# Order of the Vector engine's preamble work: the first score step and the first group's output-weight split in a hand-synchronised attention plus gated low-rank FFN kernel

A Trainium2 kernel in raw Bass, reviewed for correctness before it was run.

## The reference

~~~python
import numpy as np
import jax
import jax.numpy as jnp
def _softmax(x, axis=-1):
    return jax.nn.softmax(x, axis=axis)
def _gelu(x):
    return jax.nn.gelu(x, approximate=True)
def _silu(x):
    return jax.nn.silu(x)
def _sigmoid(x):
    return jax.nn.sigmoid(x)
def _layernorm(x, axis=-1, eps=1e-05):
    m = jnp.mean(x, axis=axis, keepdims=True)
    v = jnp.var(x, axis=axis, keepdims=True)
    return (x - m) / jnp.sqrt(v + eps)
def _scatter_add(tgt, idx, src, axis=0):
    return tgt.at[idx].add(src)
def _segment_sum(src, seg, n):
    return jax.ops.segment_sum(src, seg, n)
kernel_name = 'mk_prb_d1_jaxref_r8_d83dfd'
def setup_inputs(seed: int=0):
    np.random.seed(seed)
    _w = jnp.asarray
    def _L0_attn_setup():
        import jax, jax.numpy as jnp
        import numpy as np
        H = 32
        G = 8
        D = 128
        HID = 512
        THETA = 10000.0
        def _rope(x, pos):
            half = D // 2
            inv_freq = 1.0 / THETA ** (jnp.arange(0, half, dtype=jnp.float32) / half)
            ang = pos[:, None].astype(jnp.float32) * inv_freq[None, :]
            cos = jnp.cos(ang)[None, None]
            sin = jnp.sin(ang)[None, None]
            x1, x2 = (x[..., :half], x[..., half:])
            return jnp.concatenate([x1 * cos - x2 * sin, x1 * sin + x2 * cos], axis=-1)
        key = jax.random.key(seed)
        ks = jax.random.split(key, 9)
        s = 0.02
        return {'hidden_states': jax.random.normal(ks[0], (1, 256, HID), jnp.float32), 'Wq': jax.random.normal(ks[1], (HID, H * D), jnp.float32) * s, 'bq': jnp.zeros((H * D,), jnp.float32), 'Wk': jax.random.normal(ks[2], (HID, G * D), jnp.float32) * s, 'bk': jnp.zeros((G * D,), jnp.float32), 'Wv': jax.random.normal(ks[3], (HID, G * D), jnp.float32) * s, 'bv': jnp.zeros((G * D,), jnp.float32), 'Wo': jax.random.normal(ks[4], (H * D, HID), jnp.float32) * s, 'bo': jnp.zeros((HID,), jnp.float32)}
    _L0_attn_in = _L0_attn_setup()
    def _L0_ffn_setup():
        import jax, jax.numpy as jnp
        import numpy as np
        ALPHA = 32
        R = 16
        SCALING = ALPHA / R
        key = jax.random.key(seed)
        k1, k2, k3, k4 = jax.random.split(key, 4)
        B_, S, D = (4, 256, 512)
        H, r, O = (8, R, 512)
        x = jax.random.normal(k1, (B_, S, D), dtype=jnp.float32)
        A = jax.random.normal(k2, (H, r, D), dtype=jnp.float32) * 0.02
        Bm = jax.random.normal(k3, (H, O, r), dtype=jnp.float32) * 0.02
        Wr = jax.random.normal(k4, (H, D), dtype=jnp.float32) * 0.02
        br = jnp.zeros((H,), dtype=jnp.float32)
        return {'x': x, 'A': A, 'B': Bm, 'Wr': Wr, 'br': br}
    _L0_ffn_in = _L0_ffn_setup()
    _d = {'L0_attn_hidden_states': _L0_attn_in['hidden_states'], 'L0_attn_Wq': _L0_attn_in['Wq'], 'L0_attn_bq': _L0_attn_in['bq'], 'L0_attn_Wk': _L0_attn_in['Wk'], 'L0_attn_bk': _L0_attn_in['bk'], 'L0_attn_Wv': _L0_attn_in['Wv'], 'L0_attn_bv': _L0_attn_in['bv'], 'L0_attn_Wo': _L0_attn_in['Wo'], 'L0_attn_bo': _L0_attn_in['bo'], 'L0_ffn_A': _L0_ffn_in['A'], 'L0_ffn_B': _L0_ffn_in['B'], 'L0_ffn_Wr': _L0_ffn_in['Wr'], 'L0_ffn_br': _L0_ffn_in['br']}
    _x0 = _d['L0_attn_hidden_states']
    _d['L0_attn_hidden_states'] = jax.random.normal(jax.random.fold_in(jax.random.key(seed), 1), (1, 1024, 512), dtype=_x0.dtype)
    del _x0
    return _d
def reference(L0_attn_hidden_states, L0_attn_Wq, L0_attn_bq, L0_attn_Wk, L0_attn_bk, L0_attn_Wv, L0_attn_bv, L0_attn_Wo, L0_attn_bo, L0_ffn_A, L0_ffn_B, L0_ffn_Wr, L0_ffn_br):
    def _L0_attn_ref(hidden_states, Wq, bq, Wk, bk, Wv, bv, Wo, bo):
        import jax, jax.numpy as jnp
        import numpy as np
        H = 32
        G = 8
        D = 128
        HID = 512
        THETA = 10000.0
        def _rope(x, pos):
            half = D // 2
            inv_freq = 1.0 / THETA ** (jnp.arange(0, half, dtype=jnp.float32) / half)
            ang = pos[:, None].astype(jnp.float32) * inv_freq[None, :]
            cos = jnp.cos(ang)[None, None]
            sin = jnp.sin(ang)[None, None]
            x1, x2 = (x[..., :half], x[..., half:])
            return jnp.concatenate([x1 * cos - x2 * sin, x1 * sin + x2 * cos], axis=-1)
        B, S, _ = hidden_states.shape
        R = H // G
        q = hidden_states @ Wq + bq
        k = hidden_states @ Wk + bk
        v = hidden_states @ Wv + bv
        q = q.reshape(B, S, H, D).transpose(0, 2, 1, 3)
        k = k.reshape(B, S, G, D).transpose(0, 2, 1, 3)
        v = v.reshape(B, S, G, D).transpose(0, 2, 1, 3)
        pos = jnp.arange(S)
        q = _rope(q, pos)
        k = _rope(k, pos)
        qg = q.reshape(B, G, R, S, D)
        scores = jnp.einsum('bgrsd,bgtd->bgrst', qg, k) / jnp.sqrt(jnp.float32(D))
        causal = jnp.tril(jnp.ones((S, S), dtype=bool))
        scores = jnp.where(causal[None, None, None], scores, jnp.finfo(scores.dtype).min)
        probs = jax.nn.softmax(scores, axis=-1)
        ctx = jnp.einsum('bgrst,bgtd->bgrsd', probs, v)
        ctx = ctx.reshape(B, H, S, D).transpose(0, 2, 1, 3).reshape(B, S, H * D)
        return ctx @ Wo + bo
    def _L0_ffn_ref(x, A, B, Wr, br):
        import jax, jax.numpy as jnp
        import numpy as np
        ALPHA = 32
        R = 16
        SCALING = ALPHA / R
        H = A.shape[0]
        router_logits = jnp.einsum('bsd,hd->bsh', x, Wr) + br
        scores = H * jax.nn.softmax(router_logits, axis=-1)
        low = jnp.einsum('bsd,hrd->bshr', x, A)
        out = jnp.einsum('bshr,hor,bsh->bso', low, B, scores)
        return SCALING * out
    x = L0_attn_hidden_states
    xn = _layernorm(x, axis=-1)
    x = x + _L0_attn_ref(xn, L0_attn_Wq, L0_attn_bq, L0_attn_Wk, L0_attn_bk, L0_attn_Wv, L0_attn_bv, L0_attn_Wo, L0_attn_bo) + _L0_ffn_ref(xn, L0_ffn_A, L0_ffn_B, L0_ffn_Wr, L0_ffn_br)
    return x
_drawn_inputs = setup_inputs
def setup_inputs(seed=0):
    import zlib
    import numpy as np
    out = dict(_drawn_inputs(seed))
    spreads = {'L0_attn_bq': (0.0, 0.8),
     'L0_attn_bk': (0.0, 0.8),
     'L0_attn_bv': (0.0, 0.1),
     'L0_attn_bo': (0.0, 0.1),
     'L0_ffn_br': (0.0, 0.1)}
    factors = {'L0_attn_Wq': 6.127, 'L0_attn_Wk': 5.973}
    for name, (base, spread) in spreads.items():
        noise = np.random.default_rng([zlib.crc32(name.encode()), seed]).standard_normal(out[name].shape)
        drawn = base * np.exp(spread * noise) if base else spread * noise
        out[name] = jnp.asarray(drawn.astype(out[name].dtype))
    for name, factor in factors.items():
        out[name] = (out[name] * factor).astype(out[name].dtype)
    return out
~~~

## The kernel before

This version deadlocked:

~~~text
DeadlockException: Deadlock detected!
simulate(): machine quiescent with 20 timeline(s) still parked — deadlock:
  core 0 I-1000: parked on DeviceAcquire { device: Engine { engine: Activation, component: WAIT_STAGE }, role: OTHER, parts: DeviceParts { mask: 65535, mode: 0 } }
  core 0 I-2629: parked on SemWait { wait: SyncWait { sync_type: semaphore, id: 111, ant_name: Some("wo_loaded0"), wait_mode: sem_ge_imm, wait_value: Some(32), wait_reg: None }, receive_overhead_ns: 7 }
  core 0 I-2631: parked on DeviceAcquire { device: Engine { engine: DVE, component: WAIT_STAGE }, role: OTHER, parts: DeviceParts { mask: 65535, mode: 0 } }
  core 0 I-2633: parked on DeviceAcquire { device: Engine { engine: DVE, component: WAIT_STAGE }, role: OTHER, parts: DeviceParts { mask: 65535, mode: 0 } }
  core 0 I-2635: parked on DeviceAcquire { device: Engine { engine: DVE, component: WAIT_STAGE }, role: OTHER, parts: DeviceParts { mask: 65535, mode: 0 } }
  core 0 I-2637: parked on DeviceAcquire { device: Engine { engine: DVE, component: WAIT_STAGE }, role: OTHER, parts: DeviceParts { mask: 65535, mode: 0 } }
  core 0 I-2639: parked on DeviceAcquire { device: Engine { engine: DVE, component: WAIT_STAGE }, role: OTHER, parts: DeviceParts { mask: 65535, mode: 0 } }
  core 0 I-2641: parked on DeviceAcquire { device: Engine { engine: DVE, component: WAIT_STAGE }, role: OTHER, parts: DeviceParts { mask: 65535, mode: 0 } }
[cut]
~~~

~~~python
from contextlib import ExitStack
import numpy as np
import concourse.bass as bass
from concourse import mybir
F32 = mybir.dt.float32
F32R = mybir.dt.float32r
BF16 = mybir.dt.bfloat16
ALU = mybir.AluOpType
ACT = mybir.ActivationFunctionType
AX = mybir.AxisListType
P = 128
S, HID = 1024, 512
H, G, D = 32, 8, 128
R = H // G
E, RANK = 8, 16
ER = E * RANK
KT = HID // P
NT = S // P
HALF = S // 2
BLOCKS = NT * (NT + 1) // 2
EPS = 1e-5
SCALE = float(D) ** -0.5
FFN_SCALE = 2.0 * E
MASKED = -1e30
UNITS = 2 + R
K_UNIT, V_UNIT, Q_UNIT = 0, 1, 2
PAIR = 2
PASSES = G // PAIR
STEPS = PAIR * NT
PT_SLOTS = 3
PRE_TURNS = NT + 1
SCORE_JOB = {0: (1, K_UNIT), 1: (1, Q_UNIT), 2: (1, Q_UNIT + 1), 3: (1, Q_UNIT + 3),
             4: (0, K_UNIT), 5: (0, Q_UNIT), 6: (0, Q_UNIT + 1), 7: (0, Q_UNIT + 3)}
ATTEND_JOB = {0: (1, V_UNIT), 2: (1, Q_UNIT + 2), 4: (0, V_UNIT), 6: (0, Q_UNIT + 2)}
V_TURN_STEPS = (1, 5)
SPLIT_UNITS = {1: (0, 1), 2: (2, 3), 3: (4, 5)}
SPLIT_WO = {4: 0, 5: 1, 6: 2, 7: 3}
def job_of(table, ls):
    gl, i = divmod(ls, NT)
    if i not in table:
        return None
    c, unit = table[i]
    return gl + (c == 0), c, unit
def job_index(it, gl, c, unit):
    return it * (2 * UNITS * PAIR) + 2 * UNITS * gl + UNITS * c + unit
def rope_index(it, gl, c, unit):
    return it * (2 * (UNITS - 1) * PAIR) + 2 * (UNITS - 1) * gl + (UNITS - 1) * c + max(0, unit - 1)
def v_index(it, gl, c):
    return it * (2 * PAIR) + 2 * gl + c
def turn_local(ls, t, final):
    gl, i = divmod(ls, NT)
    in_final = final and gl == PAIR - 1
    return gl * (BLOCKS + 2) + i * (i + 1) // 2 + t + (i >= 1) + (i >= 5 and not in_final)
def block_local(ls, t):
    gl, i = divmod(ls, NT)
    return gl * BLOCKS + i * (i + 1) // 2 + t
def half_slot(gl, c):
    return 2 if c else gl % 2
def build(nc, x, wq, wk, wv, wo, biases, bo, cos_t, sin_t, aw, b_t, br, out):
    x_v = x.rearrange("a (n p) d -> p (a n) d", p=P)
    out_v = out.rearrange("a (n p) d -> p (a n) d", p=P)
    w_v = {K_UNIT: wk.rearrange("(k p) n -> p k n", p=P),
           V_UNIT: wv.rearrange("(k p) n -> p k n", p=P),
           Q_UNIT: wq.rearrange("(k p) n -> p k n", p=P)}
    aw_v = aw.rearrange("(k p) n -> p k n", p=P)
    with ExitStack() as ctx:
        def sb(name, shape, dt=F32):
            return ctx.enter_context(nc.sbuf_tensor(name, shape, dt))
        def ps(name, shape):
            return ctx.enter_context(nc.psum_tensor(name, shape, F32))
        def sem(name):
            return ctx.enter_context(nc.semaphore(name))
        xT_hi = sb("xT_hi", [P, KT, S], F32R)
        xT_lo = sb("xT_lo", [P, KT, S], F32R)
        kT_hi = sb("kT_hi", [P, 3, HALF], F32R)
        kT_lo = sb("kT_lo", [P, 3, HALF], F32R)
        v_hi = sb("v_hi", [P, 3, HALF // P, D], F32R)
        v_lo = sb("v_lo", [P, 3, HALF // P, D], F32R)
        qT_hi = sb("qT_hi", [P, R, S], F32R)
        qT_lo = sb("qT_lo", [P, R, S], F32R)
        w_hi = sb("w_hi", [P, UNITS, KT, D], F32R)
        w_lo = sb("w_lo", [P, UNITS, KT, D], F32R)
        wo_hi = sb("wo_hi", [P, 2, R, HID], F32R)
        wo_lo = sb("wo_lo", [P, 2, R, HID], F32R)
        w_stage = sb("w_stage", [P, 2, KT, D])
        wo_stage = sb("wo_stage", [P, 2, HID])
        cos_sb = sb("cos_sb", [P, S])
        sin_sb = sb("sin_sb", [P, S])
        acc = sb("acc", [P, NT, HID])
        probs = sb("probs", [P, R, S])
        pT_hi = sb("pT_hi", [P, PT_SLOTS, R * P], F32R)
        pT_lo = sb("pT_lo", [P, PT_SLOTS, R * P], F32R)
        rot = sb("rot", [P, 2, HALF])
        straight = sb("straight", [P, 2, HALF])
        vT = sb("vT", [P, HALF])
        ctx_hi = sb("ctx_hi", [P, R * P], F32R)
        ctx_lo = sb("ctx_lo", [P, R * P], F32R)
        bias_all = sb("bias_all", [P, G, UNITS])
        bias_now = sb("bias_now", [P, 2, UNITS])
        ident = sb("ident", [P, P])
        ident_b = sb("ident_b", [P, P], BF16)
        mask_b = sb("mask_b", [P, P], BF16)
        neg_max = sb("neg_max", [P, R])
        exp_bias = sb("exp_bias", [P, R])
        row_sum = sb("row_sum", [P, R])
        row_inv = sb("row_inv", [P, R])
        stats = sb("stats", [P, NT, 6])
        mean_var = sb("mean_var", [P, NT, 2])
        std = sb("std", [P, NT])
        rstd = sb("rstd", [P, NT])
        logits = sb("logits", [P, NT, E])
        br_sb = sb("br_sb", [P, E])
        gate_neg = sb("gate_neg", [P, NT])
        gate_sum = sb("gate_sum", [P, NT])
        gate_inv = sb("gate_inv", [P, NT])
        xn = probs[:, 0, :].rearrange("p (b d) -> p b d", b=2)
        xT_f = probs[:, 1, :].rearrange("p (b k t) -> p b k t", b=2, k=KT)
        aw_sb = probs[:, 2, 0:KT * (ER + E)].rearrange("p (k n) -> p k n", k=KT)
        lowT = probs[:, 2, KT * (ER + E):KT * (ER + E) + 2 * P].rearrange("p (b t) -> p b t", b=2)
        bt_sb = probs[:, 3, 0:HID]
        bo_sb = probs[:, 3, HID:2 * HID]
        low = wo_stage[:, :, :].rearrange("p b (n e) -> p (b n) e", e=ER)
        score_ps = [ps("score0", [P, S]), ps("score1", [P, S])]
        turn_ps = [ps("turn0", [P, HID]), ps("turn1", [P, HID])]
        ctx_ps = ps("ctx", [P, HID])
        proj_ps = ps("proj", [P, HALF])
        x_loaded = [sem("x_loaded0"), sem("x_loaded1")]
        aw_loaded, bias_loaded, br_loaded = sem("aw_loaded"), sem("bias_loaded"), sem("br_loaded")
        cos_loaded, sin_loaded = sem("cos_loaded"), sem("sin_loaded")
        bt_loaded, bo_loaded = sem("bt_loaded"), sem("bo_loaded")
        w_loaded = [sem("w_loaded0"), sem("w_loaded1")]
        wo_loaded = [sem("wo_loaded0"), sem("wo_loaded1")]
        out_stored = sem("out_stored")
        turned = sem("turned")
        scored = sem("scored")
        projected = sem("projected")
        block_summed = sem("block_summed")
        out_projected = sem("out_projected")
        gated_in = sem("gated_in")
        low_turned = sem("low_turned")
        ffn_out = sem("ffn_out")
        turn_hi = sem("turn_hi")
        exps = sem("exps")
        v_taken = sem("v_taken")
        swapped = sem("swapped")
        ctx_hi_done = sem("ctx_hi_done")
        std_done = sem("std_done")
        xT_f_done = sem("xT_f_done")
        gate_exp = sem("gate_exp")
        lowT_done = sem("lowT_done")
        turn_lo = sem("turn_lo")
        max_done = sem("max_done")
        bias_done = sem("bias_done")
        inv_done = sem("inv_done")
        probs_done = sem("probs_done")
        cos_done = sem("cos_done")
        ctx_lo_done = sem("ctx_lo_done")
        acc_added = sem("acc_added")
        ln_step = sem("ln_step")
        xn_done = sem("xn_done")
        low_read = sem("low_read")
        gate_step = sem("gate_step")
        const_step = sem("const_step")
        consts_done = sem("consts_done")
        w_hi_done, w_split = sem("w_hi_done"), sem("w_split")
        wo_hi_done, wo_split = sem("wo_hi_done"), sem("wo_split")
        biases_set = sem("biases_set")
        bo_added = sem("bo_added")
        sin_done, rope_summed, rope_hi = sem("sin_done"), sem("rope_summed"), sem("rope_hi")
        roped = sem("roped")
        block = ctx.enter_context(nc.Block())
        def split_dst(gl, c, unit):
            if unit == K_UNIT:
                return kT_hi[:, half_slot(gl, c), :], kT_lo[:, half_slot(gl, c), :]
            h = unit - Q_UNIT
            return qT_hi[:, h, c * HALF:(c + 1) * HALF], qT_lo[:, h, c * HALF:(c + 1) * HALF]
        @block.sync
        def _(sp):
            def load_unit(g, u):
                view = w_v[min(u, Q_UNIT)]
                col = g * (R * D) + (u - Q_UNIT) * D if u >= Q_UNIT else g * D
                sp.dma_start(w_stage[:, u % 2], view[:, :, bass.ds(col, D)]).then_inc(w_loaded[u % 2], 16)
            def load_wo(g, h):
                sp.dma_start(wo_stage[:, h % 2, :], wo[bass.ds(g * (R * D) + h * D, D), :])\
                    .then_inc(wo_loaded[h % 2], 16)
            for c in range(2):
                sp.dma_start(acc[:, c * NT // 2:(c + 1) * NT // 2, :],
                             x_v[:, c * NT // 2:(c + 1) * NT // 2, :]).then_inc(x_loaded[c], 16)
            for u in range(UNITS):
                if u >= 2:
                    sp.wait_ge(w_split, u - 1)
                load_unit(0, u)
            for h in range(R):
                if h < 2:
                    sp.wait_ge(low_turned, NT)
                else:
                    sp.wait_ge(wo_split, h - 1)
                load_wo(0, h)
            def one_pass(it, final):
                for gl in range(PAIR):
                    if final and gl == PAIR - 1:
                        break
                    for u in range(UNITS):
                        sp.wait_ge(w_split, it * (UNITS * PAIR) + UNITS * (gl + 1) + u - 1)
                        load_unit(it * PAIR + gl + 1, u)
                    for h in range(R):
                        sp.wait_ge(wo_split, it * (R * PAIR) + R * (gl + 1) + h - 1)
                        load_wo(it * PAIR + gl + 1, h)
            with sp.Fori(0, PASSES - 1) as it:
                one_pass(it, False)
            one_pass(PASSES - 1, True)
            for i in range(NT):
                sp.wait_ge(acc_added, NT + (G - 1) * NT + i + 1)
                sp.dma_start(out_v[:, i, :], acc[:, i, :]).then_inc(out_stored, 16)
            sp.wait_ge(out_stored, 16 * NT)
        @block.gpsimd
        def _(pool):
            def split_unit(it, gl, u):
                n = it * (UNITS * PAIR) + UNITS * gl + u
                pool.wait_ge(w_hi_done, n + 1)
                pool.tensor_tensor(w_lo[:, u], w_stage[:, u % 2], w_hi[:, u].bitcast(F32),
                                   ALU.subtract).then_inc(w_split, 1)
            def split_wo(it, gl, h):
                n = it * (R * PAIR) + R * gl + h
                pool.wait_ge(wo_hi_done, n + 1)
                pool.tensor_tensor(wo_lo[:, gl % 2, h, :], wo_stage[:, h % 2, :],
                                   wo_hi[:, gl % 2, h, :].bitcast(F32), ALU.subtract).then_inc(wo_split, 1)
            def rope(it, gl, c, unit):
                n = rope_index(it, gl, c, unit)
                b = rope_index(0, gl, c, unit) % 2
                hi, lo = split_dst(gl, c, unit)
                pool.wait_ge(swapped, (n + 1) * 2)
                pool.tensor_tensor(rot[:, b], rot[:, b], sin_sb[:, c * HALF:(c + 1) * HALF],
                                   ALU.mult).then_inc(sin_done, 1)
                pool.wait_ge(sin_done, n + 1)
                pool.wait_ge(cos_done, n + 1)
                pool.tensor_tensor(hi, straight[:, b], rot[:, b], ALU.add).then_inc(rope_hi, 1)
                pool.wait_ge(rope_hi, n + 1)
                pool.tensor_tensor(straight[:, b], straight[:, b], rot[:, b], ALU.add).then_inc(rope_summed, 1)
                pool.wait_ge(rope_summed, n + 1)
                pool.tensor_tensor(lo, straight[:, b], hi.bitcast(F32), ALU.subtract).then_inc(roped, 1)
            def set_biases(g, slot):
                pool.tensor_copy(bias_now[:, slot:slot + 1, :], bias_all[:, bass.ds(g, 1), :]).then_inc(biases_set, 1)
            pool.memset(ident[:], 0.0).then_inc(const_step, 1)
            pool.memset(ident_b[:], 0.0).then_inc(const_step, 1)
            pool.memset(mask_b[:], 0.0).then_inc(const_step, 1)
            pool.wait_ge(const_step, 3)
            for tile in (ident, ident_b):
                pool.affine_select(out=tile[:], in_=tile[:], compare_op=ALU.not_equal, fill=1.0, base=0,
                                   pattern=[[-1, P]], channel_multiplier=1).then_inc(consts_done, 1)
            pool.affine_select(out=mask_b[:], in_=mask_b[:], compare_op=ALU.is_ge, fill=MASKED, base=0,
                               pattern=[[-1, P]], channel_multiplier=1).then_inc(consts_done, 1)
            pool.wait_ge(bias_loaded, 16)
            set_biases(0, 0)
            for u in range(4):
                split_unit(0, 0, u)
            pool.wait_ge(bo_loaded, 16)
            def add_bo(n):
                pool.wait_ge(xn_done, n + 1)
                pool.tensor_tensor(acc[:, n, :], acc[:, n, :], bo_sb, ALU.add).then_inc(bo_added, 1)
            for n in range(4):
                add_bo(n)
            for u in range(4, UNITS):
                split_unit(0, 0, u)
            for n in range(4, NT):
                add_bo(n)
            pool.wait_ge(sin_loaded, 16)
            for u in (K_UNIT, *range(Q_UNIT, UNITS)):
                rope(0, 0, 0, u)
            rope(0, *job_of(SCORE_JOB, 0))
            for h in range(R):
                split_wo(0, 0, h)
            def one_pass(it, final):
                for ls in range(STEPS):
                    gl, i = divmod(ls, NT)
                    in_final = final and gl == PAIR - 1
                    job = job_of(ATTEND_JOB, ls)
                    if job and job[2] != V_UNIT and not (in_final and job[1] == 0):
                        rope(it, *job)
                    if not in_final:
                        for u in SPLIT_UNITS.get(i, ()):
                            split_unit(it, gl + 1, u)
                        if i == 1:
                            set_biases(it * PAIR + gl + 1, (gl + 1) % 2)
                        if i in SPLIT_WO:
                            split_wo(it, gl + 1, SPLIT_WO[i])
                    if final and ls == STEPS - 1:
                        break
                    job = job_of(SCORE_JOB, ls + 1)
                    if not (final and job[0] >= PAIR):
                        rope(it, *job)
            with pool.Fori(0, PASSES - 1) as it:
                one_pass(it, False)
            one_pass(PASSES - 1, True)
        @block.scalar
        def _(act):
            def take_job(it, gl, c, unit):
                act.wait_ge(projected, job_index(it, gl, c, unit) + 1)
                bias = bias_now[:, gl % 2, unit:unit + 1]
                if unit == V_UNIT:
                    act.activation(vT[:, :], proj_ps[:, :], ACT.Identity, bias=bias).then_inc(v_taken, 1)
                    return
                n = rope_index(it, gl, c, unit)
                b = rope_index(0, gl, c, unit) % 2
                if not (isinstance(n, int) and n < 2):
                    act.wait_ge(rope_summed, n - 1)
                m = D // 2
                act.activation(rot[0:m, b, :], proj_ps[m:D, :], ACT.Identity, bias=bias[m:D]).then_inc(swapped, 1)
                act.activation(rot[m:D, b, :], proj_ps[0:m, :], ACT.Identity, bias=bias[0:m]).then_inc(swapped, 1)
            def exp_head(it, ls, h):
                n = it * (STEPS * R) + ls * R + h
                w = (ls % NT + 1) * P
                act.wait_ge(bias_done, n + 1)
                act.activation(probs[:, h, 0:w], score_ps[h % 2][:, 0:w], ACT.Exp, bias=exp_bias[:, h:h + 1],
                               scale=SCALE, accum_out=row_sum[:, h:h + 1]).then_inc(exps, 1)
            def v_turn_hi(it, ls, final):
                u = turn_local(ls, 0, final) - 1
                gl, i = divmod(ls, NT)
                slot = half_slot(gl + (i == 5), i == 1)
                act.wait_ge(turned, it * (PAIR * (BLOCKS + 2)) + PRE_TURNS + u + 1)
                act.activation(v_hi[:, slot].rearrange("p b d -> p (b d)"), turn_ps[(PRE_TURNS + u) % 2][:, :],
                               ACT.Copy).then_inc(turn_hi, 1)
            act.dma_start(aw_sb, aw_v).then_inc(aw_loaded, 16)
            act.dma_start(bias_all[:], biases).then_inc(bias_loaded, 16)
            act.dma_start(br_sb[:], br.partition_broadcast(P)).then_inc(br_loaded, 16)
            act.dma_start(cos_sb[:], cos_t).then_inc(cos_loaded, 16)
            act.dma_start(sin_sb[:], sin_t).then_inc(sin_loaded, 16)
            act.dma_start(bo_sb, bo.partition_broadcast(P)).then_inc(bo_loaded, 16)
            act.dma_start(bt_sb, b_t).then_inc(bt_loaded, 16)
            act.wait_ge(ln_step, 2)
            act.activation(std[:], std[:], ACT.Sqrt).then_inc(std_done, 1)
            for n in range(NT):
                act.wait_ge(turned, n + 1)
                if n >= 2:
                    act.wait_ge(gated_in, n - 1)
                src = turn_ps[n % 2][:, :].rearrange("p (k t) -> p k t", k=KT)
                act.activation(xT_f[:, n % 2], src, ACT.Copy).then_inc(xT_f_done, 1)
                act.activation(xT_hi[:, :, n * P:(n + 1) * P], src, ACT.Copy).then_inc(turn_hi, 1)
            act.wait_ge(gate_step, 3)
            act.activation(logits[:], logits[:], ACT.Exp).then_inc(gate_exp, 1)
            def take_lowT(n):
                act.wait_ge(low_turned, n + 1)
                if n >= 2:
                    act.wait_ge(ffn_out, n - 1)
                act.activation(lowT[:, n % 2], score_ps[n % 2][:, HID:HID + P], ACT.Copy).then_inc(lowT_done, 1)
            act.wait_ge(biases_set, 1)
            for u in range(UNITS):
                take_job(0, 0, 0, u)
                take_lowT(u)
            act.wait_ge(turned, NT + 1)
            act.activation(v_hi[:, 0].rearrange("p b d -> p (b d)"), turn_ps[NT % 2][:, :],
                           ACT.Copy).then_inc(turn_hi, 1)
            for n in range(UNITS, NT):
                take_lowT(n)
            exp_head(0, 0, 0)
            exp_head(0, 0, 1)
            take_job(0, *job_of(SCORE_JOB, 0))
            exp_head(0, 0, 2)
            exp_head(0, 0, 3)
            def one_pass(it, final):
                for ls in range(STEPS):
                    gl, i = divmod(ls, NT)
                    in_final = final and gl == PAIR - 1
                    if i in V_TURN_STEPS and not (in_final and i == 5):
                        v_turn_hi(it, ls, final)
                    for t in range(i + 1):
                        u, p = turn_local(ls, t, final), block_local(ls, t)
                        act.wait_ge(turned, it * (PAIR * (BLOCKS + 2)) + PRE_TURNS + u + 1)
                        act.wait_ge(block_summed, it * (PAIR * BLOCKS) + p + 1)
                        act.activation(pT_hi[:, p % PT_SLOTS, :], turn_ps[(PRE_TURNS + u) % 2][:, :],
                                       ACT.Copy).then_inc(turn_hi, 1)
                        if t == min(i, 1):
                            job = job_of(ATTEND_JOB, ls)
                            if job and not (in_final and job[1] == 0):
                                if job[2] == V_UNIT:
                                    act.wait_ge(biases_set, it * PAIR + job[0] + 1)
                                take_job(it, *job)
                    act.wait_ge(block_summed, it * (PAIR * BLOCKS) + block_local(ls, i) + 1 + PT_SLOTS)
                    act.activation(ctx_hi[:], ctx_ps[:, :], ACT.Copy).then_inc(ctx_hi_done, 1)
                    if final and ls == STEPS - 1:
                        break
                    exp_head(it, ls + 1, 0)
                    exp_head(it, ls + 1, 1)
                    job = job_of(SCORE_JOB, ls + 1)
                    if not (final and job[0] >= PAIR):
                        if job[2] == K_UNIT:
                            act.wait_ge(biases_set, it * PAIR + job[0] + 1)
                        take_job(it, *job)
                    exp_head(it, ls + 1, 2)
                    exp_head(it, ls + 1, 3)
            with act.Fori(0, PASSES - 1) as it:
                one_pass(it, False)
            one_pass(PASSES - 1, True)
        @block.vector
        def _(dve):
            def lo_part(out_lo, src_ps, hi):
                return dve.tensor_tensor(out_lo, src_ps, hi.bitcast(F32), ALU.subtract)
            def times_cos(it, gl, c, unit):
                n = rope_index(it, gl, c, unit)
                b = rope_index(0, gl, c, unit) % 2
                dve.wait_ge(swapped, (n + 1) * 2)
                if not (isinstance(n, int) and n < 2):
                    dve.wait_ge(roped, n - 1)
                dve.scalar_tensor_tensor(straight[:, b], proj_ps[:, :], bias_now[:, gl % 2, unit:unit + 1],
                                         cos_sb[:, c * HALF:(c + 1) * HALF], ALU.add, ALU.mult)\
                    .then_inc(cos_done, 1)
            def row_max(it, ls, h):
                n = it * (STEPS * R) + ls * R + h
                w = (ls % NT + 1) * P
                dve.wait_ge(scored, n + 1)
                dve.tensor_reduce(neg_max[:, h:h + 1], score_ps[h % 2][:, 0:w], AX.X, ALU.max).then_inc(max_done, 1)
                dve.wait_ge(max_done, n + 1)
                dve.tensor_scalar(exp_bias[:, h:h + 1], neg_max[:, h:h + 1], -SCALE, None, ALU.mult)\
                    .then_inc(bias_done, 1)
            def normalise(it, ls, h):
                n = it * (STEPS * R) + ls * R + h
                w = (ls % NT + 1) * P
                dve.wait_ge(exps, n + 1)
                dve.reciprocal(row_inv[:, h:h + 1], row_sum[:, h:h + 1]).then_inc(inv_done, 1)
                dve.wait_ge(inv_done, n + 1)
                dve.tensor_scalar(probs[:, h, 0:w], probs[:, h, 0:w], row_inv[:, h:h + 1], None, ALU.mult)\
                    .then_inc(probs_done, 1)
            def score_part(it, ls, job):
                row_max(it, ls, 0)
                row_max(it, ls, 1)
                normalise(it, ls, 0)
                normalise(it, ls, 1)
                if job:
                    times_cos(it, *job)
                row_max(it, ls, 2)
                row_max(it, ls, 3)
                normalise(it, ls, 2)
                normalise(it, ls, 3)
            def unit_hi(it, gl, u):
                dve.wait_ge(w_loaded[u % 2], (it * (UNITS * PAIR // 2) + UNITS // 2 * gl + u // 2 + 1) * 16)
                dve.tensor_copy(w_hi[:, u], w_stage[:, u % 2]).then_inc(w_hi_done, 1)
            def rows_hi(it, gl, h):
                dve.wait_ge(wo_loaded[h % 2], (it * (R * PAIR // 2) + R // 2 * gl + h // 2 + 1) * 16)
                dve.tensor_copy(wo_hi[:, gl % 2, h, :], wo_stage[:, h % 2, :]).then_inc(wo_hi_done, 1)
            for n in range(NT):
                if n % (NT // 2) == 0:
                    dve.wait_ge(x_loaded[n // (NT // 2)], 16)
                dve.bn_stats(stats[:, n, :], acc[:, n, :]).then_inc(low_read, 1)
            for n in range(NT):
                dve.wait_ge(low_read, n + 1)
                last = dve.bn_aggr(mean_var[:, n, :], stats[:, n, :])
                if n == NT - 1:
                    last.then_inc(ln_step, 1)
            dve.wait_ge(ln_step, 1)
            dve.tensor_scalar(std[:], mean_var[:, :, 1], EPS, None, ALU.add).then_inc(ln_step, 1)
            dve.wait_ge(std_done, 1)
            dve.reciprocal(rstd[:], std[:]).then_inc(ln_step, 1)
            dve.wait_ge(ln_step, 3)
            def normal_x(n):
                if n >= 2:
                    dve.wait_ge(turned, n - 1)
                dve.tensor_scalar(xn[:, n % 2], acc[:, n, :], mean_var[:, n, 0:1], rstd[:, n:n + 1],
                                  ALU.subtract, ALU.mult).then_inc(xn_done, 1)
            normal_x(0)
            for n in range(NT):
                if n + 1 < NT:
                    normal_x(n + 1)
                dve.wait_ge(turn_hi, n + 1)
                lo_part(xT_lo[:, :, n * P:(n + 1) * P],
                        turn_ps[n % 2][:, :].rearrange("p (k t) -> p k t", k=KT),
                        xT_hi[:, :, n * P:(n + 1) * P]).then_inc(turn_lo, 1)
                dve.wait_ge(gated_in, n + 1)
                dve.tensor_copy(logits[:, n, :], score_ps[n % 2][:, ER:ER + E]).then_inc(low_read, 1)
                dve.tensor_copy(low[:, n, :], score_ps[n % 2][:, 0:ER]).then_inc(low_read, 1)
                if n < UNITS:
                    unit_hi(0, 0, n)
            dve.wait_ge(low_read, 3 * NT)
            dve.wait_ge(br_loaded, 16)
            dve.tensor_tensor(logits[:], logits[:], br_sb[:, None, :].to_broadcast([P, NT, E]), ALU.add)\
                .then_inc(gate_step, 1)
            dve.wait_ge(gate_step, 1)
            dve.tensor_reduce(gate_neg[:], logits[:], AX.X, ALU.max).then_inc(gate_step, 1)
            dve.wait_ge(gate_step, 2)
            dve.tensor_tensor(logits[:], logits[:], gate_neg[:, :, None].to_broadcast([P, NT, E]), ALU.subtract)\
                .then_inc(gate_step, 1)
            dve.wait_ge(gate_exp, 1)
            dve.tensor_reduce(gate_sum[:], logits[:], AX.X, ALU.add).then_inc(gate_step, 1)
            dve.wait_ge(gate_step, 4)
            dve.reciprocal(gate_inv[:], gate_sum[:]).then_inc(gate_step, 1)
            dve.wait_ge(gate_step, 5)
            dve.tensor_scalar(gate_inv[:], gate_inv[:], FFN_SCALE, None, ALU.mult).then_inc(gate_step, 1)
            dve.wait_ge(gate_step, 6)
            dve.tensor_tensor(logits[:], logits[:], gate_inv[:, :, None].to_broadcast([P, NT, E]), ALU.mult)\
                .then_inc(gate_step, 1)
            dve.wait_ge(gate_step, 7)
            low_e = low.rearrange("p n (e r) -> p (n e) r", e=E)
            dve.tensor_tensor(low_e, low_e,
                              logits[:].rearrange("p n e -> p (n e)")[:, :, None].to_broadcast([P, NT * E, RANK]),
                              ALU.mult).then_inc(gate_step, 1)
            def add_ffn(n):
                dve.wait_ge(ffn_out, n + 1)
                dve.wait_ge(bo_added, n + 1)
                dve.tensor_tensor(acc[:, n, :], ctx_ps[:, :], acc[:, n, :], ALU.add).then_inc(acc_added, 1)
            dve.wait_ge(cos_loaded, 16)
            dve.wait_ge(biases_set, 1)
            for u in range(UNITS):
                if u != V_UNIT:
                    times_cos(0, 0, 0, u)
                if u >= 1:
                    add_ffn(u - 1)
            dve.wait_ge(turn_hi, NT + 1)
            lo_part(v_lo[:, 0].rearrange("p b d -> p (b d)"), turn_ps[NT % 2][:, :],
                    v_hi[:, 0].rearrange("p b d -> p (b d)")).then_inc(turn_lo, 1)
            for n in range(UNITS - 1, NT):
                add_ffn(n)
            for h in range(R):
                rows_hi(0, 0, h)
            score_part(0, 0, job_of(SCORE_JOB, 0))
            def one_pass(it, final):
                for ls in range(STEPS):
                    gl, i = divmod(ls, NT)
                    in_final = final and gl == PAIR - 1
                    if not in_final:
                        for u in SPLIT_UNITS.get(i, ()):
                            dve.wait_ge(projected, job_index(it, gl, 1, u) + 1)
                            unit_hi(it, gl + 1, u)
                        if i in SPLIT_WO:
                            dve.wait_ge(out_projected, it * STEPS + ls)
                            rows_hi(it, gl + 1, SPLIT_WO[i])
                    if i in V_TURN_STEPS and not (in_final and i == 5):
                        u = turn_local(ls, 0, final) - 1
                        slot = half_slot(gl + (i == 5), i == 1)
                        dve.wait_ge(turn_hi, it * (PAIR * (BLOCKS + 2)) + PRE_TURNS + u + 1)
                        lo_part(v_lo[:, slot].rearrange("p b d -> p (b d)"), turn_ps[(PRE_TURNS + u) % 2][:, :],
                                v_hi[:, slot].rearrange("p b d -> p (b d)")).then_inc(turn_lo, 1)
                    for t in range(i + 1):
                        u, p = turn_local(ls, t, final), block_local(ls, t)
                        dve.wait_ge(turn_hi, it * (PAIR * (BLOCKS + 2)) + PRE_TURNS + u + 1)
                        lo_part(pT_lo[:, p % PT_SLOTS, :], turn_ps[(PRE_TURNS + u) % 2][:, :],
                                pT_hi[:, p % PT_SLOTS, :]).then_inc(turn_lo, 1)
                        if t == min(i, 1):
                            job = job_of(ATTEND_JOB, ls)
                            if job and job[2] != V_UNIT and not (in_final and job[1] == 0):
                                times_cos(it, *job)
                    dve.wait_ge(ctx_hi_done, it * STEPS + ls + 1)
                    lo_part(ctx_lo[:], ctx_ps[:, :], ctx_hi[:]).then_inc(ctx_lo_done, 1)
                    if not (final and ls == STEPS - 1):
                        job = job_of(SCORE_JOB, ls + 1)
                        score_part(it, ls + 1, None if final and job[0] >= PAIR else job)
                    dve.wait_ge(out_projected, it * STEPS + ls + 1)
                    dve.tensor_tensor(acc[:, i, :], ctx_ps[:, :], acc[:, i, :], ALU.add).then_inc(acc_added, 1)
            with dve.Fori(0, PASSES - 1) as it:
                one_pass(it, False)
            one_pass(PASSES - 1, True)
        @block.tensor
        def _(pe):
            def three(out, pairs):
                n = len(pairs)
                for j, (a_hi, a_lo, b_hi, b_lo) in enumerate(pairs):
                    pe.matmul(out, a_hi, b_hi, start=(j == 0), stop=False)
                    pe.matmul(out, a_hi, b_lo, start=False, stop=False)
                    last = pe.matmul(out, a_lo, b_hi, start=False, stop=(j == n - 1))
                return last
            def project(it, gl, c, unit):
                if unit == V_UNIT + 1:
                    pe.wait_ge(v_taken, v_index(it, gl, c) + 1)
                elif not (isinstance(it, int) and it == 0 and gl == 0 and c == 0 and unit == 0):
                    pe.wait_ge(cos_done, rope_index(it, gl, c, unit) + (unit == V_UNIT))
                if c == 0:
                    pe.wait_ge(w_split, it * (UNITS * PAIR) + UNITS * gl + unit + 1)
                cols = slice(c * HALF, (c + 1) * HALF)
                three(proj_ps[:, :], [(w_hi[:, unit, k, :], w_lo[:, unit, k, :], xT_hi[:, k, cols], xT_lo[:, k, cols])
                                      for k in range(KT)]).then_inc(projected, 1)
            def score(it, ls, h):
                gl, i = divmod(ls, NT)
                n = it * (STEPS * R) + ls * R + h
                if not (isinstance(n, int) and n < 2):
                    pe.wait_ge(exps, n - 1)
                if i % (NT // 2) == 0:
                    pe.wait_ge(roped, rope_index(it, gl, i // (NT // 2), Q_UNIT + h) + 1)
                w = (i + 1) * P
                q_hi, q_lo = qT_hi[:, h, i * P:(i + 1) * P], qT_lo[:, h, i * P:(i + 1) * P]
                for c in range(2 if w > HALF else 1):
                    m = max(2 * P, min(HALF, w - c * HALF))
                    o = score_ps[h % 2][:, c * HALF:c * HALF + m]
                    slot = half_slot(gl, c)
                    diagonal = w - c * HALF <= HALF
                    pe.matmul(o, q_hi, kT_hi[:, slot, 0:m], start=True, stop=False)
                    pe.matmul(o, q_hi, kT_lo[:, slot, 0:m], start=False, stop=False)
                    last = pe.matmul(o, q_lo, kT_hi[:, slot, 0:m], start=False, stop=not diagonal)
                last = pe.matmul(score_ps[h % 2][:, w - P:w], ident_b[:], mask_b[:], start=False, stop=True)
                last.then_inc(scored, 1)
            def turn_v(u):
                for b in range(HALF // P):
                    last = pe.transpose(turn_ps[u % 2][:, b * P:(b + 1) * P], vT[:, b * P:(b + 1) * P], ident[:])
                last.then_inc(turned, 1)
            pe.wait_ge(consts_done, 3)
            pe.wait_ge(aw_loaded, 16)
            def gate_in(n):
                pe.wait_ge(xT_f_done, n + 1)
                if n >= 2:
                    pe.wait_ge(low_read, NT + 2 * (n - 1))
                for k in range(KT):
                    last = pe.matmul(score_ps[n % 2][:, 0:ER + E], xT_f[:, n % 2, k, :], aw_sb[:, k, :],
                                     start=(k == 0), stop=(k == KT - 1))
                last.then_inc(gated_in, 1)
            for n in range(NT):
                pe.wait_ge(xn_done, n + 1)
                if n >= 2:
                    pe.wait_ge(turn_lo, n - 1)
                for k in range(KT):
                    last = pe.transpose(turn_ps[n % 2][:, k * P:(k + 1) * P], xn[:, n % 2, k * P:(k + 1) * P],
                                        ident[:])
                    if n == 0 and k < PT_SLOTS:
                        last.then_inc(block_summed, 1)
                last.then_inc(turned, 1)
                if n >= 1:
                    gate_in(n - 1)
            gate_in(NT - 1)
            def turn_low(n):
                if n == 0:
                    pe.wait_ge(gate_step, 8)
                if n >= 2:
                    pe.wait_ge(lowT_done, n - 1)
                pe.transpose(score_ps[n % 2][:, HID:HID + P], low[:, n, :], ident[:]).then_inc(low_turned, 1)
            def ffn(n):
                pe.wait_ge(lowT_done, n + 1)
                if n == 0:
                    pe.wait_ge(bt_loaded, 16)
                else:
                    pe.wait_ge(acc_added, n)
                pe.matmul(ctx_ps[:, :], lowT[:, n % 2, :], bt_sb, start=True, stop=True).then_inc(ffn_out, 1)
            pe.wait_ge(turn_lo, NT)
            for u in range(UNITS):
                project(0, 0, 0, u)
                turn_low(u)
                if u >= 1:
                    ffn(u - 1)
            pe.wait_ge(v_taken, 1)
            turn_v(NT)
            for n in range(UNITS, NT):
                turn_low(n)
                ffn(n - 1)
            ffn(NT - 1)
            score(0, 0, 0)
            score(0, 0, 1)
            project(0, *job_of(SCORE_JOB, 0))
            score(0, 0, 2)
            score(0, 0, 3)
            def one_pass(it, final):
                for ls in range(STEPS):
                    gl, i = divmod(ls, NT)
                    in_final = final and gl == PAIR - 1
                    turns = it * (PAIR * (BLOCKS + 2)) + PRE_TURNS
                    if i in V_TURN_STEPS and not (in_final and i == 5):
                        u = turn_local(ls, 0, final) - 1
                        pe.wait_ge(turn_lo, turns + u - 1)
                        pe.wait_ge(v_taken, v_index(it, gl + (i == 5), i == 1) + 1)
                        turn_v(PRE_TURNS + u)
                    def turn(t):
                        u = turn_local(ls, t, final)
                        pe.wait_ge(turn_lo, turns + u - 1)
                        for h in range(R):
                            last = pe.transpose(turn_ps[(PRE_TURNS + u) % 2][:, h * P:(h + 1) * P],
                                                probs[:, h, t * P:(t + 1) * P], ident[:])
                        last.then_inc(turned, 1)
                    pe.wait_ge(probs_done, it * (STEPS * R) + ls * R + R)
                    turn(0)
                    if i >= 1:
                        turn(1)
                    job = job_of(ATTEND_JOB, ls)
                    if job and not (in_final and job[1] == 0):
                        project(it, *job)
                    for t in range(i + 1):
                        if t + 2 <= i:
                            turn(t + 2)
                        u, p = turn_local(ls, t, final), block_local(ls, t)
                        if t == 0:
                            pe.wait_ge(acc_added, it * STEPS + NT + ls)
                        pe.wait_ge(turn_lo, turns + u + 1)
                        slot, b = half_slot(gl, t // (NT // 2)), t % (NT // 2)
                        pe.matmul(ctx_ps[:, :], v_hi[:, slot, b, :], pT_hi[:, p % PT_SLOTS, :],
                                  start=(t == 0), stop=False)
                        pe.matmul(ctx_ps[:, :], v_lo[:, slot, b, :], pT_hi[:, p % PT_SLOTS, :],
                                  start=False, stop=False)
                        last = pe.matmul(ctx_ps[:, :], v_hi[:, slot, b, :], pT_lo[:, p % PT_SLOTS, :],
                                         start=False, stop=(t == i))
                        last.then_inc(block_summed, 1)
                    if not (final and ls == STEPS - 1):
                        score(it, ls + 1, 0)
                        score(it, ls + 1, 1)
                        job = job_of(SCORE_JOB, ls + 1)
                        if not (final and job[0] >= PAIR):
                            project(it, *job)
                        score(it, ls + 1, 2)
                        score(it, ls + 1, 3)
                    pe.wait_ge(ctx_lo_done, it * STEPS + ls + 1)
                    if i == 0:
                        pe.wait_ge(wo_split, it * (R * PAIR) + R * gl + R)
                    three(ctx_ps[:, :], [(ctx_hi[:, h * P:(h + 1) * P], ctx_lo[:, h * P:(h + 1) * P],
                                          wo_hi[:, gl % 2, h, :], wo_lo[:, gl % 2, h, :])
                                         for h in range(R)]).then_inc(out_projected, 1)
            with pe.Fori(0, PASSES - 1) as it:
                one_pass(it, False)
            one_pass(PASSES - 1, True)
def rope_tables():
    half = D // 2
    inv = (1.0 / np.float32(10000.0) ** (np.arange(half, dtype=np.float32) / np.float32(half))).astype(np.float32)
    ang = (np.arange(S, dtype=np.float32)[None, :] * inv[:, None]).astype(np.float32).astype(np.float64)
    cos, sin = np.cos(ang).astype(np.float32), np.sin(ang).astype(np.float32)
    return np.concatenate([cos, cos]), np.concatenate([-sin, sin])
def kernel(**inputs):
    import numpy as _np
    import concourse.bacc as _bacc
    from concourse import mybir as _mybir
    from concourse.bass_utils import run_bass_kernel_spmd as _run
    nc = _bacc.Bacc("TRN2", target_bir_lowering=False, num_devices=1, dynamic_dma_scratch_size=1024)
    a = {k[3:]: _np.asarray(v) for k, v in inputs.items()}
    cos_t, sin_t = rope_tables()
    per_group = [a["attn_bk"].reshape(G, 1, D), a["attn_bv"].reshape(G, 1, D), a["attn_bq"].reshape(G, R, D)]
    arrays = {
        "x": a["attn_hidden_states"], "wq": a["attn_Wq"], "wk": a["attn_Wk"], "wv": a["attn_Wv"],
        "wo": a["attn_Wo"],
        "biases": _np.concatenate(per_group, axis=1).transpose(2, 0, 1),
        "bo": a["attn_bo"], "cos_t": cos_t, "sin_t": sin_t,
        "aw": _np.concatenate([a["ffn_A"].reshape(ER, HID), a["ffn_Wr"]]).transpose(1, 0),
        "b_t": a["ffn_B"].transpose(0, 2, 1).reshape(ER, HID),
        "br": a["ffn_br"],
    }
    arrays = {k: _np.ascontiguousarray(v) for k, v in arrays.items()}
    args = [nc.dram_tensor(k, v.shape, _mybir.dt.from_np(v.dtype), kind="ExternalInput").ap()
            for k, v in arrays.items()]
    out = nc.dram_tensor("out", (1, S, HID), _mybir.dt.float32, kind="ExternalOutput").ap()
    build(nc, *args, out)
    r = _run(nc, [arrays], core_ids=[0])
    return r.results[0]["out"]
~~~

## The change

The kernel computes layernorm, grouped-query causal attention with rotary embedding, and a softmax-gated low-rank FFN in raw engine programs, using hi/lo float32r splits for near-fp32 matmuls. The previous version stalled because the Vector engine waited for staged `wo` rows that could only arrive after work it had not yet done. The change lets the Vector engine run the first score step, including its cosine product, before it rounds the four `wo` rows of group 0. GpSimd can then finish its pending rope, release the staging buffers, and let the loads proceed.

~~~diff
--- before.py
+++ after.py
@@ -507,11 +507,11 @@
             lo_part(v_lo[:, 0].rearrange("p b d -> p (b d)"), turn_ps[NT % 2][:, :],
                     v_hi[:, 0].rearrange("p b d -> p (b d)")).then_inc(turn_lo, 1)
             for n in range(UNITS - 1, NT):
                 add_ffn(n)
+            score_part(0, 0, job_of(SCORE_JOB, 0))
             for h in range(R):
                 rows_hi(0, 0, h)
-            score_part(0, 0, job_of(SCORE_JOB, 0))
             def one_pass(it, final):
                 for ls in range(STEPS):
                     gl, i = divmod(ls, NT)
                     in_final = final and gl == PAIR - 1
~~~

## The check

The check is the build for the chip, then a run in the instruction-level simulator with its race detector on. The run must end, and the outputs must be finite and agree with the reference within bounds. The ways it can end:

A. it passes
B. a data race: two accesses to the same memory (SBUF, PSUM or DRAM) that nothing orders, a PSUM bank conflict among them
C. a semaphore race: a wait that different increments can meet, or an increment or clear that is not ordered with a wait and can change what the wait sees
D. deadlock or hang: instructions wait on each other for ever, whether the build finds the cycle, the simulator stops, or the run times out
E. NaN or inf turns up in an output or on the way
F. wrong values: finite, but they differ from the reference by more than the check allows
G. a read of memory that was never written or still holds another tile's data, or an access out of bounds
H. the build refuses the kernel: no space, an operand or instruction that the hardware rules do not allow, or a check of the builder such as low-precision accumulation
I. the chip stops the program with an error

## The review, before the run

**The old cycle.** `rows_hi(0, 0, 2)` waits for `wo_loaded[0]` >= 32, which matches the parked instruction in the report.
- That load waits for `wo_split` >= 1.
- GpSimd runs `rope(0, *job_of(SCORE_JOB, 0))` before its `split_wo` calls.
- That rope (index 5) needs `cos_done` >= 6, and the sixth increment comes from `times_cos` inside `score_part(0, 0, ...)`, which stood after the `rows_hi` calls.

**The new order, engine by engine.**
- PE runs scores 0 and 1, which need `roped` >= 2 and 3. It then projects K c=1, which needs `cos_done` >= 5; the preamble supplies five.
- ACT takes the job after `rope_summed` >= 4.
- DVE `times_cos` needs `swapped` >= 12 and `roped` >= 4. GpSimd reaches both counts from ropes 0–4, without any `wo` split.
- Scores 2 and 3 need `roped` >= 4 and 5, and `exps` >= 1 and 2.
- GpSimd then finishes rope 5 and waits for `wo_hi_done`. DVE supplies rows 0 and 1, the splits release the stages, and rows 2 and 3 load.
- PE first needs `wo_split` >= 4 at the out-projection of step 0, after this point. No cycle remains here.

**Steady-state weights.**
- Unit splits run at i=1,2,3. Unit 4 at i=3 needs `w_split` >= 9 in the first group, which is unit 2's split on GpSimd at i=2. That follows rope 8, which needs no DVE work later than step 2.
- `wo` row h=2 at i=6 needs `wo_split` >= 5, supplied at i=4.
- Overwriting `w_hi` is held by `dve.wait_ge(projected, job_index(it, gl, 1, u) + 1)`; `w_lo` follows through `w_hi_done`.
- `wo_hi` and `wo_lo` alternate by group.

**Turn counts.** There are nine preamble turns, then 38 per group (36 blocks plus two V turns, at local indices 1 and 16). The last group has 37, and `turn_local` drops the i=5 term for it. Each pass adds 76, so bank parity is kept. Waiting for `turn_lo` >= `turns + u - 1` frees exactly the turn two back.

**Block counts.** Three seed increments make `block_summed` >= p+1 mean that block p-3 is summed. 72 blocks per pass is divisible by three slots.

**PSUM banks.**
- `score_ps`: PE, then DVE max, then ACT exp through `bias_done`, then PE through `exps` >= n-1.
- `proj_ps`: ACT, then DVE through `swapped`, then PE through `cos_done`, or `v_taken` after V.
- `turn_ps`: ACT, then DVE through `turn_hi`, then PE through `turn_lo`.
- `ctx_ps`: `block_summed`, `ctx_hi_done`, `ctx_lo_done`, `out_projected` and `acc_added`, with `ffn_out` in the preamble, serialise every user.

No two engines overlap on a bank. The two-bank score tile starts one group per bank, and the mask matmul lands in the diagonal's bank, consistent with the Trainium skill's PSUM page on zero regions.

**Aliases.** `xn`, `xT_f`, `aw_sb`, `lowT`, `bt_sb` and `bo_sb` live in `probs`. The first exp reaches ACT through `scored`, after every PE read; `bo_added` covers GpSimd's reads. `low` shares `wo_stage`, and the first loads wait for `low_turned` >= 8.

**Reused SBUF.**
- `rot` waits for `rope_summed` >= n-1 and `straight` for `roped` >= n-1.
- kT and v slots: c=0 alternates between 0 and 1, and c=1 uses slot 2 after the previous group's last reader on PE.
- `bias_now` is replaced at i=1, after the older group's jobs ended at i=3 of its own group.

**Semaphores.** Each compute semaphore has one incrementing engine. Successive DMAs on a `w_loaded` or `wo_loaded` semaphore are separated by the split waits. `out_stored` is waited only at its full 128.

**Numerics and space.** Gate factor 16, the `[-sin, sin]` table, exp bias `-SCALE * max`, and masking with -1e30 before the maximum all match the reference. Columns beyond `w` are never read. SBUF use is about 220 KiB and PSUM is exactly eight banks; the previous version already built with these.

**Least trust.** The main loop's rope handoff among ACT, DVE, GpSimd and PE deserves the least, since the previous run never reached the loop. Its counts close by hand.

Chances: A 0.80, B 0.05, C 0.02, D 0.06, E 0.01, F 0.04, G 0.01, H 0.005, I 0.005.

Forecast: A.

## The result

The version passed the check.

## Why

**What was wrong before.** The only wait the report prints in full is `wo_loaded0` at 32. On the Vector engine that is `rows_hi(0, 0, 2)`, whose value is `(0 + 0 + 2 // 2 + 1) * 16` = 32.

In the old code order, `rows_hi` for h = 0..3 stood first and `score_part(0, 0, ...)` after it. The circle, each part against its own program order, was as follows.

- Vector: parked in `rows_hi(0, 0, 2)`, with `score_part` behind it.
- Sync: `load_wo(0, 2)` stands after `sp.wait_ge(wo_split, h - 1)`, here `wo_split` >= 1.
- GpSimd: the first `split_wo(0, 0, h)` stands after `rope(0, *job_of(SCORE_JOB, 0))`. That rope has index 5, and its first wait is `swapped` >= 12.
- Scalar: the last two `swapped` increments come from `take_job`, which stands after `exp_head(0, 0, 0)`. That call waits for `bias_done` >= 1.
- `bias_done` is raised by `row_max`, inside the `score_part` that Vector had not reached.

**Why the new order holds.** `score_part` needs nothing from the `wo` split.

- Scores 0 and 1 need `roped` >= 2 and 3, which the preamble ropes 0 to 4 give.
- The K projection for c = 1 needs `cos_done` >= 5, and the preamble runs exactly five `times_cos`.
- Scalar then needs `rope_summed` >= 4. Vector needs `roped` >= 4 and Scalar's twelfth `swapped`.
- After that GpSimd completes rope 5 and reaches `split_wo`. Vector reaches rows 0 and 1, whose loads wait for `low_turned` >= 8, behind Sync's earlier `w_split` waits, and for no `wo_split` count. Two splits release the two stage slots for rows 2 and 3.
- PE needs `wo_split` >= 4 only before the first output projection, which is later.

The two versions differ only in this order: one deadlocked and the other passed. That decides the point. A smaller move, with `rows_hi` ahead of `times_cos` but after the first `row_max` calls, would still close the circle. Rope 5 also waits for `cos_done` >= 6 (not run).

**Why the loop holds.** By hand, no engine reached its main loop in the old run, so only the passing run speaks for it.

- Slots chosen in Python must repeat each pass: 76 turns (two banks), 20 ropes (two buffers) and 72 blocks (three `pT` slots) all divide evenly. An odd rope or turn count per pass would have swapped the buffers against the semaphore counts.
- `block_summed` starts at three, through `if n == 0 and k < PT_SLOTS`. Thus p + 1 means block p - 3 is summed. Without the seed Scalar would wait for block 0 before writing it (not run).
- `proj_ps` passes from Scalar to Vector by `swapped`, then to PE by `cos_done`, or by `v_taken` after a V unit.
- `score_ps` returns to PE by `exps` >= n - 1.
- `bias_now` is read by Vector without its own wait on `biases_set` in the loop. The wait on `swapped` covers it, because Scalar waited for `biases_set` first.

**Not settled.** The report is cut, so the Sync, Scalar and GpSimd links are read from code. The pass does not show how much margin the values have, nor that each wait is needed.

## On a chip

A simulator pass leaves open how the float32r hi/lo products and the `Exp` and `Sqrt` tables round on silicon. The Trainium skill's ScalarE page says those functions are piecewise cubics that are not fp32-exact; for float32r nothing is shown. No chip run is shown, so instruction and DMA timing there is open too, though the code orders its accesses by completion semaphores and each engine's program order, not by timing.

## The review in hindsight

The forecast was right. The deciding step was to list what the moved `score_part` waits for ("without any `wo` split") and to find no `wo` count among it. Counting the loop as well mattered, because the previous run had not reached it.

The review's account of the old cycle is right but not the whole of it. Rope 5 "needs `cos_done` >= 6", and `times_cos` stood behind the parked `rows_hi`, so that circle is real. GpSimd stops earlier, though, because `rope` waits for `swapped` first, and that wait leads through Scalar's `exp_head(0, 0, 0)` and `bias_done`. The review does not name this second path, which fits the parked Activation timeline in the report.

The review also writes "needs `swapped` >= 12 and `roped` >= 4. GpSimd reaches both counts from ropes 0–4". That holds if the two counts are `rope_summed`, named in the bullet before, and `roped`, which GpSimd raises. It does not hold for `swapped`, which Scalar raises in `take_job`. The conclusion stands either way: that job needs `projected` >= 7, `rope_summed` >= 4 and the two `exp_head` calls before it, and none of these needs a `wo` split.

## What to carry to other kernels

When work is moved within one engine's program to break a deadlock, list every wait inside the moved block and follow each to its incrementer, through each engine's own program order. The circle here crossed Vector, Sync, GpSimd and Scalar, and the report, as cut, printed only one wait in full. Then count the loops behind the old stall as if new, since the stalled run says nothing about them.
